# First full version: sign convolution with group-mean subtraction, a 32-slot input ring, Pool-built row windows and hand-placed semaphores on five engines

A Trainium2 kernel in raw Bass, reviewed for correctness before it was run.

## The reference

~~~python
import numpy as np
import jax
import jax.numpy as jnp
def _softmax(x, axis=-1):
    return jax.nn.softmax(x, axis=axis)
def _gelu(x):
    return jax.nn.gelu(x, approximate=True)
def _silu(x):
    return jax.nn.silu(x)
def _sigmoid(x):
    return jax.nn.sigmoid(x)
def _layernorm(x, axis=-1, eps=1e-5):
    m = jnp.mean(x, axis=axis, keepdims=True)
    v = jnp.var(x, axis=axis, keepdims=True)
    return (x - m) / jnp.sqrt(v + eps)
def _scatter_add(tgt, idx, src, axis=0):
    return tgt.at[idx].add(src)
def _segment_sum(src, seg, n):
    return jax.ops.segment_sum(src, seg, n)
kernel_name = 'mk_conv_preact_d1_conv_nchw32_f22e5e'
def setup_inputs(seed: int = 0):
    np.random.seed(seed)
    _w = jnp.asarray
    def _rec_inputs():
        import jax
        import jax.numpy as jnp
        _gk = jax.random.key(seed)
        x = -9.26e-05 + 0.9999 * jax.random.normal(jax.random.fold_in(_gk, 1), (8, 32, 384, 384), jnp.float32)
        return x
    x = _rec_inputs()
    def _L0_conv_setup():
        import jax, jax.numpy as jnp
        import numpy as np
        from jax import lax
        def ste_sign(t):
            return t + lax.stop_gradient(jnp.sign(t) - t)
        key = jax.random.key(seed)
        kx, kw = jax.random.split(key)
        x = jax.random.normal(kx, (8, 32, 384, 384), dtype=jnp.float32)
        W = jax.random.normal(kw, (32, 32, 3, 3), dtype=jnp.float32)
        return {'x': x, 'W': W}
    _L0_conv_all = _L0_conv_setup()
    _L0_conv_in = {k: v for k, v in _L0_conv_all.items() if k in ('W', )}
    del _L0_conv_all
    return {
        "x": x,
        "L0_conv_W": _L0_conv_in["W"],
    }
def reference(x, L0_conv_W):
    import jax
    import jax.numpy as jnp
    def _L0_conv_ref(x, W):
        import jax, jax.numpy as jnp
        import numpy as np
        from jax import lax
        def ste_sign(t):
            return t + lax.stop_gradient(jnp.sign(t) - t)
        xb = ste_sign(x)
        wb = ste_sign(W)
        out = lax.conv_general_dilated(xb, wb, window_strides=(1, 1), padding=[(1, 1), (1, 1)], dimension_numbers=('NCHW', 'OIHW', 'NCHW'))
        return out
    def _gn(v, G=16, eps=1e-5):
        B_, C_, H_, W_ = v.shape
        g = v.reshape(B_, G, C_ // G, H_, W_)
        m = jnp.mean(g, axis=(2, 3, 4), keepdims=True)
        s = jnp.var(g, axis=(2, 3, 4), keepdims=True)
        return ((g - m) / jnp.sqrt(s + eps)).reshape(v.shape)
    def _ln_c(v, eps=1e-6):
        m = jnp.mean(v, axis=1, keepdims=True)
        s = jnp.var(v, axis=1, keepdims=True)
        return (v - m) / jnp.sqrt(s + eps)
    def _ln_t(v, eps=1e-5):
        m = jnp.mean(v, axis=-1, keepdims=True)
        s = jnp.var(v, axis=-1, keepdims=True)
        return (v - m) / jnp.sqrt(s + eps)
    def _to_tokens(v):
        B_, C_, H_, W_ = v.shape
        return v.reshape(B_, C_, H_ * W_).transpose(0, 2, 1)
    def _from_tokens(t, like):
        B_, C_, H_, W_ = like.shape
        return t.transpose(0, 2, 1).reshape(B_, C_, H_, W_)
    x = x + _L0_conv_ref(_gn(x), L0_conv_W)
    return x
_drawn_inputs = setup_inputs
def setup_inputs(seed=0):
    import zlib
    import numpy as np
    out = dict(_drawn_inputs(seed))
    spreads = {}
    factors = {}
    for name, (base, spread) in spreads.items():
        noise = np.random.default_rng([zlib.crc32(name.encode()), seed]).standard_normal(out[name].shape)
        drawn = base * np.exp(spread * noise) if base else spread * noise
        out[name] = jnp.asarray(drawn.astype(out[name].dtype))
    for name, factor in factors.items():
        out[name] = (out[name] * factor).astype(out[name].dtype)
    return out
~~~

## The kernel

A first version; none has passed the check yet.

The kernel computes x + conv3x3(sign(x − group mean), sign(W)). It drops the division by the standard deviation because that cannot change a sign. Each 16-row chunk sits in a 32-slot SBUF ring from load to store, so x is read from DRAM once, and VectorE sums the next image's chunks while the current image is convolved. ScalarE writes signs into one window buffer and Pool completes the two windows with copies that keep every partition in place. TensorE then produces output rows 0–1 and 2–3 of each four-row block as two 64-column tiles, and VectorE adds the result into the ring slot in place.

~~~python
from contextlib import ExitStack
import numpy as np
import concourse.bass as bass
from concourse import mybir
BATCH, CH, H, W = 8, 32, 384, 384
GROUP_CH = 2
TAPS = 3
ROWS = 128 // CH
BLOCKS = 4
CHUNKS = H // (ROWS * BLOCKS)
FREE = BLOCKS * W
TOTAL = BATCH * CHUNKS
UNROLL = 4
GROUPS = CHUNKS // UNROLL
RING = 32
RING_GROUPS = RING // UNROLL
LOAD_LAG = 2
WINDOWS = UNROLL
SETS = 2
BANK = 512
PITCH = W + 4
TILE = 64
MEAN_AT = 2
WINDOW_ROWS = ((0, 1, 2, -1), (4, 1, 2, 3))
OUT_ROWS = ((0, 1), (2, 3))
def build(nc, x, weights, same_group, out):
    F32, BF16, I32 = mybir.dt.float32, mybir.dt.bfloat16, mybir.dt.int32
    ACT, ALU, AX = mybir.ActivationFunctionType, mybir.AluOpType, mybir.AxisListType
    with ExitStack() as stack:
        sbuf = lambda name, shape, dt: stack.enter_context(nc.sbuf_tensor(name, shape, dt))
        sem = lambda name: stack.enter_context(nc.semaphore(name))
        ring = sbuf("ring", [128, RING, FREE], F32)
        win_a = sbuf("win_a", [128, WINDOWS * BLOCKS, PITCH], BF16)
        win_b = sbuf("win_b", [128, WINDOWS * BLOCKS, PITCH], BF16)
        raw_weights = sbuf("raw_weights", [128, 2 * TAPS * TILE], F32)
        sign_weights = sbuf("sign_weights", [128, 2 * TAPS * TILE], BF16)
        group_matrix = sbuf("group_matrix", [128, 128], F32)
        chunk_sums = sbuf("chunk_sums", [128, CHUNKS], F32)
        image_sum = sbuf("image_sum", [128, 1], F32)
        minus_mean = sbuf("minus_mean", [128, 1], F32)
        psum = [stack.enter_context(nc.psum_tensor(f"psum_{s}", [128, BLOCKS, BANK], F32)) for s in range(SETS)]
        loaded = [sem(f"loaded_{d}") for d in range(UNROLL)]
        stored = [sem(f"stored_{d}") for d in range(UNROLL)]
        constants_in = sem("constants_in")
        weights_signed = sem("weights_signed")
        windows_zeroed = sem("windows_zeroed")
        summed = sem("summed")
        image_summed = sem("image_summed")
        group_summed = sem("group_summed")
        mean_taken = sem("mean_taken")
        signed = sem("signed")
        windows_ready = sem("windows_ready")
        convolved = sem("convolved")
        added = sem("added")
        block = stack.enter_context(nc.Block())
        @block.sync
        def _(sp):
            def load(group, d, slot_group):
                sp.dma_start(ring[:, slot_group * UNROLL + d, :], x[group * UNROLL + d]).then_inc(loaded[d], 16)
            sp.dma_start(raw_weights[:], weights).then_inc(constants_in, 16)
            sp.dma_start(group_matrix[:], same_group).then_inc(constants_in, 16)
            def standing_alone(*waits):
                for semaphore, count in [(s, sp.snap(c)) for s, c in waits]:
                    sp.wait_ge(semaphore, count)
                sp.wait_ge(constants_in, 32)
            def store(group, d):
                sp.dma_start(out[group * UNROLL + d],
                             ring[:, (group % RING_GROUPS) * UNROLL + d, :]).then_inc(stored[d], 16)
            def reload(group, d):
                standing_alone((stored[d], group * 16 + 16), (loaded[d], (group + RING_GROUPS) * 16))
                load(group + RING_GROUPS, d, group % RING_GROUPS)
            for d in range(UNROLL):
                load(0, d, 0)
            with sp.Fori(1, RING_GROUPS) as group:
                for d in range(UNROLL):
                    standing_alone((loaded[d], group * 16))
                    load(group, d, group)
            refills = BATCH * GROUPS - RING_GROUPS
            for d in range(UNROLL):
                sp.wait_ge(added, d + SETS + 1)
                store(0, d)
                if d >= LOAD_LAG:
                    sp.wait_ge(stored[d - LOAD_LAG], 16)
                    sp.wait_ge(loaded[d - LOAD_LAG], RING_GROUPS * 16)
                    load(RING_GROUPS, d - LOAD_LAG, 0)
            with sp.Fori(1, refills) as group:
                for d in range(UNROLL):
                    standing_alone((added, group * UNROLL + (d + SETS + 1)))
                    store(group, d)
                    if d >= LOAD_LAG:
                        reload(group, d - LOAD_LAG)
                    else:
                        reload(group - 1, d - LOAD_LAG + UNROLL)
            for d in range(UNROLL - LOAD_LAG, UNROLL):
                sp.wait_ge(stored[d], refills * 16)
                sp.wait_ge(loaded[d], (BATCH * GROUPS - 1) * 16)
                load(BATCH * GROUPS - 1, d, (refills - 1) % RING_GROUPS)
            with sp.Fori(refills, BATCH * GROUPS) as group:
                for d in range(UNROLL):
                    standing_alone((added, group * UNROLL + (d + SETS + 1)), (stored[d], group * 16))
                    store(group, d)
            for d in range(UNROLL):
                sp.wait_ge(stored[d], BATCH * GROUPS * 16)
        @block.vector
        def _(dve):
            def chunk_sum(group, column_group, d):
                dve.wait_ge(loaded[d], group * 16 + 16)
                nc.vector.tensor_reduce(chunk_sums[:, bass.ds(column_group * UNROLL + d, 1)],
                                        ring[:, (group % RING_GROUPS) * UNROLL + d, :],
                                        AX.X, ALU.add).then_inc(summed, 1)
            def image_total(image):
                dve.wait_ge(summed, (image + 1) * CHUNKS)
                nc.vector.tensor_reduce(image_sum[:], chunk_sums[:], AX.X, ALU.add).then_inc(image_summed, 1)
            def add(group, d):
                n = group * UNROLL + d
                slot = ring[:, (group % RING_GROUPS) * UNROLL + d, :].rearrange("p (k w) -> p k w", k=BLOCKS)
                dve.wait_ge(convolved, n + WINDOWS + 1)
                nc.vector.tensor_tensor(slot, psum[d % SETS][:, :, 0:W], slot, ALU.add).then_inc(added, 1)
            def image(b, sum_next, sum_after):
                with dve.Fori(0, GROUPS - 1) as g:
                    for d in range(UNROLL):
                        add(b * GROUPS + g, d)
                        if sum_next:
                            chunk_sum((b + 1) * GROUPS + g + 1, g + 1, d)
                if sum_next:
                    image_total(b + 1)
                    dve.wait_ge(image_summed, b + 2)
                for d in range(UNROLL):
                    add(b * GROUPS + (GROUPS - 1), d)
                    if sum_after:
                        chunk_sum((b + 2) * GROUPS, 0, d)
            dve.sem_inc(added, SETS)
            with dve.Fori(0, GROUPS) as g:
                for d in range(UNROLL):
                    chunk_sum(g, g, d)
            image_total(0)
            dve.wait_ge(image_summed, 1)
            for d in range(UNROLL):
                chunk_sum(GROUPS, 0, d)
            with dve.Fori(0, BATCH - 2) as b:
                image(b, True, True)
            image(BATCH - 2, True, False)
            image(BATCH - 1, False, False)
        @block.scalar
        def _(act):
            act.wait_ge(constants_in, 32)
            nc.scalar.activation(sign_weights[:], raw_weights[:], ACT.Sign).then_inc(weights_signed, 1)
            act.wait_ge(windows_zeroed, 1)
            with act.Fori(0, BATCH) as b:
                act.wait_ge(group_summed, b + 1)
                nc.scalar.activation(minus_mean[:], psum[0][:, 0, 0:1], ACT.Copy,
                                     scale=-1.0 / (GROUP_CH * H * W)).then_inc(mean_taken, 1)
                act.wait_ge(mean_taken, b + 1)
                with act.Fori(0, GROUPS) as g:
                    for d in range(UNROLL):
                        n = (b * GROUPS + g) * UNROLL + d
                        act.wait_ge(convolved, n + 1)
                        slot = ring[:, ((b * GROUPS + g) % RING_GROUPS) * UNROLL + d, :]
                        nc.scalar.activation(win_b[:, d * BLOCKS:(d + 1) * BLOCKS, 1:1 + W],
                                             slot.rearrange("p (k w) -> p k w", k=BLOCKS),
                                             ACT.Sign, bias=minus_mean[:]).then_inc(signed, 1)
        @block.gpsimd
        def _(pool):
            SLOTS = WINDOWS * BLOCKS
            a, b_ = win_a[:].bitcast(I32), win_b[:].bitcast(I32)
            r0, r3, most = slice(0, CH), slice(3 * CH, 4 * CH), slice(0, 3 * CH)
            nc.gpsimd.memset(b_, 0)
            nc.gpsimd.memset(a, 0).then_inc(windows_zeroed, 1)
            def windows(group, first, last):
                for d in range(UNROLL):
                    n = group * UNROLL + d
                    k, end = d * BLOCKS, (d + 1) * BLOCKS
                    pool.wait_ge(signed, n + 1)
                    pool.wait_ge(convolved, n + WINDOWS - 2)
                    pool.wait_ge(windows_zeroed, 1)
                    nc.gpsimd.tensor_copy(a[most, k:end], b_[most, k:end])
                    if d < UNROLL - 1:
                        nc.gpsimd.tensor_copy(a[r3, k + 1:end + 1], b_[r3, k:end])
                    else:
                        nc.gpsimd.tensor_copy(a[r3, k + 1:end], b_[r3, k:end - 1])
                        if last:
                            nc.gpsimd.memset(a[r3, 0:1], 0)
                        else:
                            nc.gpsimd.tensor_copy(a[r3, 0:1], b_[r3, end - 1:end])
                    if d > 0:
                        nc.gpsimd.tensor_copy(b_[r0, k - 1:end - 1], a[r0, k:end]).then_inc(windows_ready, 1)
                    else:
                        nc.gpsimd.tensor_copy(b_[r0, k:end - 1], a[r0, k + 1:end])
                        if not first:
                            nc.gpsimd.tensor_copy(b_[r0, SLOTS - 1:SLOTS], a[r0, 0:1]).then_inc(windows_ready, 1)
                if last:
                    nc.gpsimd.memset(b_[r0, SLOTS - 1:SLOTS], 0).then_inc(windows_ready, 1)
            with pool.Fori(0, BATCH) as b:
                windows(b * GROUPS, True, False)
                with pool.Fori(1, GROUPS - 1) as g:
                    windows(b * GROUPS + g, False, False)
                windows(b * GROUPS + (GROUPS - 1), False, True)
        @block.tensor
        def _(pe):
            def group_sum(image):
                pe.wait_ge(image_summed, image + 1)
                nc.tensor.matmul(psum[0][:, 0, 0:1], group_matrix[:], image_sum[:],
                                 start=True, stop=True).then_inc(group_summed, 1)
                pe.wait_ge(mean_taken, image + 1)
            def convolve(group, d):
                n = group * UNROLL + d
                pe.wait_ge(windows_ready, n + 1)
                for k in range(BLOCKS):
                    for dx in range(TAPS):
                        for tile, window in enumerate((win_a, win_b)):
                            at = (tile * TAPS + dx) * TILE
                            done = nc.tensor.matmul(
                                psum[d % SETS][tile * TILE:(tile + 1) * TILE, k, 0:W],
                                sign_weights[:, at:at + TILE], window[:, d * BLOCKS + k, dx:dx + W],
                                start=(dx == 0), stop=(dx == TAPS - 1))
                done.then_inc(convolved, 1)
            def image(b, mean_next):
                with pe.Fori(0, GROUPS - 1) as g:
                    for d in range(UNROLL):
                        pe.wait_ge(added, (b * GROUPS + g) * UNROLL + d + 1)
                        convolve(b * GROUPS + g, d)
                for d in range(UNROLL):
                    last = b * GROUPS + (GROUPS - 1)
                    pe.wait_ge(added, last * UNROLL + d + 1)
                    if mean_next and d == MEAN_AT:
                        group_sum(b + 1)
                    convolve(last, d)
            pe.sem_inc(convolved, WINDOWS)
            pe.wait_ge(constants_in, 32)
            pe.wait_ge(weights_signed, 1)
            group_sum(0)
            with pe.Fori(0, BATCH - 1) as b:
                image(b, True)
            image(BATCH - 1, False)
def kernel(x, L0_conv_W):
    import concourse.bacc as bacc
    from concourse.bass_utils import run_bass_kernel_spmd
    xs = np.asarray(x).reshape(BATCH, CH, CHUNKS, BLOCKS, ROWS, W).transpose(0, 2, 4, 1, 3, 5)
    xs = np.ascontiguousarray(xs).reshape(TOTAL, 128, FREE)
    w = np.asarray(L0_conv_W)
    ws = np.zeros((ROWS, CH, 2, TAPS, 2, CH), w.dtype)
    for tile in range(2):
        for i, row in enumerate(WINDOW_ROWS[tile]):
            for o, out_row in enumerate(OUT_ROWS[tile]):
                dy = row - out_row + TAPS // 2
                if 0 <= dy < TAPS:
                    ws[i, :, tile, :, o, :] = w[:, :, dy, :].transpose(1, 2, 0)
    ws = ws.reshape(128, 2 * TAPS * TILE)
    group = (np.arange(128) % CH) // GROUP_CH
    same = (group[:, None] == group[None, :]).astype(np.float32)
    nc = bacc.Bacc("TRN2", target_bir_lowering=False, num_devices=1, dynamic_dma_scratch_size=1024)
    F32 = mybir.dt.float32
    x_in = nc.dram_tensor("x_chunks", xs.shape, F32, kind="ExternalInput").ap()
    w_in = nc.dram_tensor("weights", ws.shape, F32, kind="ExternalInput").ap()
    g_in = nc.dram_tensor("same_group", same.shape, F32, kind="ExternalInput").ap()
    o_out = nc.dram_tensor("out_chunks", xs.shape, F32, kind="ExternalOutput").ap()
    build(nc, x_in, w_in, g_in, o_out)
    result = run_bass_kernel_spmd(nc, [{"x_chunks": xs, "weights": ws, "same_group": same}], core_ids=[0])
    o = np.asarray(result.results[0]["out_chunks"]).reshape(BATCH, CHUNKS, ROWS, CH, BLOCKS, W)
    return np.ascontiguousarray(o.transpose(0, 3, 1, 4, 2, 5)).reshape(BATCH, CH, H, W)
~~~

## The check

The check is the build for the chip, then a run in the instruction-level simulator with its race detector on. The run must end, and the outputs must be finite and agree with the reference within bounds. The ways it can end:

A. it passes
B. a data race: two accesses to the same memory (SBUF, PSUM or DRAM) that nothing orders, a PSUM bank conflict among them
C. a semaphore race: a wait that different increments can meet, or an increment or clear that is not ordered with a wait and can change what the wait sees
D. deadlock or hang: instructions wait on each other for ever, whether the build finds the cycle, the simulator stops, or the run times out
E. NaN or inf turns up in an output or on the way
F. wrong values: finite, but they differ from the reference by more than the check allows
G. a read of memory that was never written or still holds another tile's data, or an access out of bounds
H. the build refuses the kernel: no space, an operand or instruction that the hardware rules do not allow, or a check of the builder such as low-precision accumulation
I. the chip stops the program with an error

## The review, before the run

**Space.** Ring 196608 B, two windows 24832 B, weights and small tensors about 2.9 KB: 224360 B per partition. With 1024 B of scratch this stays under 229376 B. The two PSUM tensors fill exactly eight banks.

**Ring and DMA semaphores.** Each `loaded[d]` and `stored[d]` has one DMA in flight.
- The first loads wait `(loaded[d], group * 16)`. `reload` waits for the store it replaces and for all earlier loads.
- The last reload is group 47 into slot group 39 % 8 = 7, which is correct. The drain loop waits `(stored[d], group * 16)`.
- `constants_in` has two DMAs, but every wait asks for the full 32.
- At add group G, VectorE sums group G+7. That load follows store(G−1, d+2) for d = 0, 1 and store(G, d−2) for d = 2, 3. All of those adds precede the sum, so there is no cycle.

**Sums and mean.** Image 0 gives 24 increments. Each later image gets 4 before the loop and 20 from the loop, matching `(image + 1) * CHUNKS`. `chunk_sums` is rewritten only after the `image_summed` wait. `group_sum` at d = 2 follows a wait meaning add(last, 0) is done, so `psum[0]` is free, and PE then holds for `mean_taken`. All signs of that image can proceed by then, because chunk 23 needs only convolution 19.

**PSUM.** `added` starts at 2, so convolution n follows add n−2, and reader and writer use different banks. Two accumulation groups are open in one bank, but on partitions 0–63 and 64–127. The Trainium skill's PSUM page makes the cleared region bank × quadrant, so neither start clears the other.

**Windows.** `convolved` starts at 4.
- ScalarE's `n + 1` means convolution n−4 is done. Pool's `n + WINDOWS - 2` means n−3 is done.
- That covers the write into the next chunk's first slot, `a[r3, k + 1:end + 1]`, and the wrap to `a[r3, 0:1]` at d = 3.
- ScalarE runs at most two chunks ahead of Pool, or three at an image's start, so it does not touch a slot Pool is using.
- `windows_ready` rises 23 times from copies and once from the final memset, 24 per image. Chunk j−1 becomes ready while chunk j is processed, matching `n + 1`.
- Image edges are zeroed by the two memsets under `last`, and image 0's top edge by the first memset of `a`.
- Pad columns are zeroed once and carried by the copies.

**ScalarE and VectorE ordering.** ScalarE's ring reads are ordered after the loads through `summed`, `image_summed` and `group_summed`. The in-place add follows the sign of the same chunk through `signed`, `windows_ready` and `convolved`. `minus_mean` has a wait before its first use. Its overwrite after the last sign of an image is a write after a read on a FIFO engine.

**Layout and numerics.** Window rows (0,1,2,−1) and (4,1,2,3) with `dy = row - out_row + TAPS // 2` give the correct taps. Output partition tile·64 + o·32 + co equals row·32 + co, the slot layout. Convolution sums are integers of at most 288, so they are exact. The int32 copies of bf16 ±1 pairs are multiples of 128 below 2^31 in magnitude, exact even through fp32. A rounding difference in the mean of about 3e-8 could flip about one sign in 37.7 million, which changes about 288 outputs by 2.

**Least trusted place.** Pool reads what Pool just wrote, with no wait: `tensor_copy(a[most, k:end], b_[most, k:end])`, then `tensor_copy(b_[r0, k - 1:end - 1], a[r0, k:end])`. The skill's GPSIMD page warns only about partitions that a different core wrote. Here every copy keeps its partitions, so partitions 0–31 stay on cores 0 and 1, which run in order. Only the last copy carries the increment. Its completion needs all eight cores, so the r3 copies are covered too. A stricter race detector would report this pair first.

**Remaining doubt.** The build must accept register-valued waits and `%` on loop expressions, the positional `tensor_reduce` arguments, and the 1024-byte scratch.

A 60, B 16, C 3, D 4, E 1, F 6, G 2, H 7, I 1.

Forecast: A

## The result

The version failed with a data race.

~~~text
RaceCondition: Single-core race (core 0)
READ(win_a) without proper synchronization with prior op WRITE(win_a) which is Pool instruction #7, but this READ is only synchronized with Pool instructions through #6.
Prior Instruction I-1060 :  PL TensorCopy wait:S[windows_zeroed]>=1 out=[dt.int32@win_a_set:[[3104, 96], [1, 776]]] in=[dt.int32@win_b_set:[[3104, 96], [1, 776]]] 
Current Instruction I-1062 :  PL TensorCopy out=[dt.int32@win_b_set:[[3104, 32], [1, 582]]] in=[dt.int32@win_a_set+194:[[3104, 32], [1, 582]]] 
~~~

## The repair

A later version passed the same check. Against the failing version:

~~~diff
--- before.py
+++ after.py
@@ -49,6 +49,7 @@
         group_summed = sem("group_summed")
         mean_taken = sem("mean_taken")
         signed = sem("signed")
+        rows_copied = sem("rows_copied")
         windows_ready = sem("windows_ready")
         convolved = sem("convolved")
         added = sem("added")
@@ -60,9 +61,10 @@
             sp.dma_start(raw_weights[:], weights).then_inc(constants_in, 16)
             sp.dma_start(group_matrix[:], same_group).then_inc(constants_in, 16)
             def standing_alone(*waits):
-                for semaphore, count in [(s, sp.snap(c)) for s, c in waits]:
+                counts = [(semaphore, sp.to_reg(count)) for semaphore, count in waits]
+                sp.wait_ge(constants_in, 32)
+                for semaphore, count in counts:
                     sp.wait_ge(semaphore, count)
-                sp.wait_ge(constants_in, 32)
             def store(group, d):
                 sp.dma_start(out[group * UNROLL + d],
                              ring[:, (group % RING_GROUPS) * UNROLL + d, :]).then_inc(stored[d], 16)
@@ -147,6 +149,7 @@
             nc.scalar.activation(sign_weights[:], raw_weights[:], ACT.Sign).then_inc(weights_signed, 1)
             act.wait_ge(windows_zeroed, 1)
             with act.Fori(0, BATCH) as b:
+                act.wait_ge(signed, b * CHUNKS)
                 act.wait_ge(group_summed, b + 1)
                 nc.scalar.activation(minus_mean[:], psum[0][:, 0, 0:1], ACT.Copy,
                                      scale=-1.0 / (GROUP_CH * H * W)).then_inc(mean_taken, 1)
@@ -166,14 +169,17 @@
             r0, r3, most = slice(0, CH), slice(3 * CH, 4 * CH), slice(0, 3 * CH)
             nc.gpsimd.memset(b_, 0)
             nc.gpsimd.memset(a, 0).then_inc(windows_zeroed, 1)
+            def standing_alone(*waits):
+                counts = [(semaphore, pool.to_reg(count)) for semaphore, count in waits]
+                pool.wait_ge(windows_zeroed, 1)
+                for semaphore, count in counts:
+                    pool.wait_ge(semaphore, count)
             def windows(group, first, last):
                 for d in range(UNROLL):
                     n = group * UNROLL + d
                     k, end = d * BLOCKS, (d + 1) * BLOCKS
-                    pool.wait_ge(signed, n + 1)
-                    pool.wait_ge(convolved, n + WINDOWS - 2)
-                    pool.wait_ge(windows_zeroed, 1)
-                    nc.gpsimd.tensor_copy(a[most, k:end], b_[most, k:end])
+                    standing_alone((signed, n + 1), (convolved, n + WINDOWS - 2))
+                    nc.gpsimd.tensor_copy(a[most, k:end], b_[most, k:end]).then_inc(rows_copied, 1)
                     if d < UNROLL - 1:
                         nc.gpsimd.tensor_copy(a[r3, k + 1:end + 1], b_[r3, k:end])
                     else:
@@ -182,6 +188,7 @@
                             nc.gpsimd.memset(a[r3, 0:1], 0)
                         else:
                             nc.gpsimd.tensor_copy(a[r3, 0:1], b_[r3, end - 1:end])
+                    standing_alone((rows_copied, n + 1))
                     if d > 0:
                         nc.gpsimd.tensor_copy(b_[r0, k - 1:end - 1], a[r0, k:end]).then_inc(windows_ready, 1)
                     else:
~~~

## Which parts matter

Each of these was run through the same check:

- the repair without its part at lines 63 to 65 (from `for semaphore, count in [(s, sp.snap(c)) for s, c in waits]:`) of the failing version: passed the check
- the repair without its part at lines 150 to 150 (from `act.wait_ge(group_summed, b + 1)`) of the failing version: failed with a data race ("RaceCondition: Single-core race (core 0) / WRITE(minus_mean) without proper synchronization with prior op READ(minus_mean) which is Activation instruction #26, but this WRITE is only synchronized with Activation instructions through #25. / Prior Instruction I-1035 : ACT Activation out=[dt.bfloat16@win_b_set+4657:[[6208, 128], [388, 4], [1, 384]]] in=[dt.float32@ring_set:R[Activation_tmp_1033][[49152, 128], [1, 1536]], dt.float32@minus_mean_set:[[1, 128], [1, 1]], 1, 0] func=ActivationFunctionType.Sign  update:S[signed]++1")
- the repair without its part at lines 173 to 176 (from `pool.wait_ge(signed, n + 1)`) of the failing version: deadlocked ("DeadlockException: Deadlock detected! / simulate(): machine quiescent with 41 timeline(s) still parked — deadlock: /   core 0 I-1067: parked on SemWait { wait: SyncWait { sync_type: semaphore, id: 116, ant_name: Some("rows_copied"), wait_mode: sem_ge_reg, wait_value: None, wait_reg: Some("Pool_tmp_1056") }, receive_overhead_ns: 35 }")
- only the part of the repair at lines 52 to 52 (from `windows_ready = sem("windows_ready")`) of the failing version: failed with a data race, as before
- only the part of the repair at lines 63 to 65 (from `for semaphore, count in [(s, sp.snap(c)) for s, c in waits]:`) of the failing version: failed with a data race, as before
- only the part of the repair at lines 150 to 150 (from `act.wait_ge(group_summed, b + 1)`) of the failing version: failed with a data race, as before

## Why

The fault is a read after write between two Pool instructions with no semaphore between them.

In `windows`, the copy `nc.gpsimd.tensor_copy(a[most, k:end], b_[most, k:end])` writes `win_a` on partitions 0–95. Two Pool copies later, `nc.gpsimd.tensor_copy(b_[r0, k:end - 1], a[r0, k + 1:end])` reads `win_a` on partitions 0–31. Neither it nor the copy between has a `.then_inc`, so no wait placed before the read could cover it.

The tool text fits the `d == 0` code. `PITCH` is 388 bf16, or 194 int32. The read starts at `win_a_set+194` and takes 582 = 3 × 194 elements, which is slots 1–3. The write covers 776 = 4 × 194 elements, which is slots 0–3. They overlap on partitions 0–31. The copy in between writes `a[r3, ...]`, which is other partitions. The wait printed on I-1060 is on `windows_zeroed`, which covers the earlier memsets only. The branch for `d > 0` has the same missing order: it reads `a[r0, k:end]`.

The cure has two parts that belong together. The producing copy gains `.then_inc(rows_copied, 1)`, and `standing_alone((rows_copied, n + 1))` stands before the copy that reads. There is one increment per chunk, and Pool cannot issue chunk n+1's copy before this wait. The count n + 1 is therefore met only once chunk n's own copy has completed. This is real ordering and does not merely silence the check. The same wait also orders the write of `b_[r0, ...]` after the first copy's read of those slots.

The run without the part at lines 173–176 shows the pairing. In code order the increment belongs on the copy, and the waiter follows it on the same engine. With the increment left out, Pool parks on `rows_copied`, which nothing raises, and the run deadlocks.

The line `act.wait_ge(signed, b * CHUNKS)` cures a second race that the first report hid. The repair without it fails on `WRITE(minus_mean)` against a Sign that reads `minus_mean`.
- Before `group_sum(b + 1)`, PE has convolved chunk 21 of image b, which needed 22 of that image's `windows_ready` increments.
- The 22nd comes while Pool handles chunk 22, after that chunk is signed.
- So `group_summed` orders the signs of chunks 0–22 and leaves out chunk 23.
- The report's output offset agrees: 4657 = 12 × 388 + 1, which is `d == 3`.

With the new wait, `signed` has reached 24 per finished image before the mean is overwritten. Alone, this line leaves the first race as it was.

The change to the sync engine's `standing_alone` is not needed for this check, because the repair without it passed. Declaring `rows_copied` alone changes nothing.

Three things are not settled. No run separates the reordered Pool waits from the new increment, since both lie in one part. Adding only the semaphore, its increment, a wait before the read and the `signed` wait may be enough for this check (not run). The tool's numbering of instructions (#7, #6) is not explained by what is printed, nor is which of the calls of `windows` raised the report.

## On a chip

Harm on a chip is not shown for either race. The Trainium skill's GPSIMD Engine Reference describes stale reads when a different core wrote the partitions; here partitions 0–31 are written and read by cores 0 and 1, and the page does not say that a core's own write has landed before its next instruction reads. For the overwrite of `minus_mean`, nothing shown measures a ScalarE write overtaking an earlier ScalarE read, so only the checker's objection is established.

## The review in hindsight

The review named the right place. Its least trusted pair is of the same form as the reported one, and it wrote "A stricter race detector would report this pair first." It then gave B 16 and forecast A.

The step that went wrong is resting the pair on "so partitions 0–31 stay on cores 0 and 1, which run in order". It argued from how the cores share the work and judged it likely that the detector would accept that argument. It had itself written "with no wait" and "Only the last copy carries the increment", so it had seen that no semaphore orders the pair, and it did not take that as decisive. The kernel waits on its own engine elsewhere, in `act.wait_ge(mean_taken, b + 1)` and `dve.wait_ge(image_summed, b + 2)`, which hinted that engine order alone is not counted.

The same assumption excused the second race: "Its overwrite after the last sign of an image is a write after a read on a FIFO engine." The runs show that this is refused too. Following `group_summed` back through PE and Pool would have shown that it covers the signs only through chunk 22. The review had itself noted that chunk 23's sign "needs only convolution 19", so it had seen that this sign does not wait for the next image's mean matmul; it did not ask the reverse, whether that matmul waits for the sign.

## What to carry to other kernels

In a kernel with hand-placed semaphores, list the pairs of instructions on one engine that touch the same bytes, writes after reads included (one row tile's matmuls on TensorE apart, which complete in program order), and name the increment and the wait, or the explicit drain, that order each pair. Program order on one engine satisfied this race detector in neither pair reported here. When a chain through other engines seems to give the order, count how far it reaches: here it stopped one chunk short. The race report here showed one fault of two, so go on looking after the first repair.
